# A change to a kernel

A Trainium2 kernel in raw Bass. Each change is traced through the code before it is run; then its result is given, and at the end why.

## The inputs

From the reference program:

~~~python
kernel_name = 'mk_cond_seq_d2_seqx_r4_797be2'
~~~

The reference program's inputs, by name, type and shape:

~~~text
x: float32 [8, 256, 256]
cond_256: float32 [8, 64]
fside_BxS_0: float32 [8, 256]
L0_cond_Wd: float32 [128, 256]
L0_cond_bd: float32 [128]
L0_cond_Wu: float32 [256, 128]
L0_cond_bu: float32 [256]
L0_cond_Wdd: float32 [32768, 64]
L0_cond_bdd: float32 [32768]
L0_cond_Wdu: float32 [32768, 64]
L0_cond_bdu: float32 [32768]
L1_cond_W_t1: float32 [256, 64]
L1_cond_b_t1: float32 [256]
L1_cond_W_t2: float32 [256, 256]
L1_cond_b_t2: float32 [256]
L1_cond_W_c: float32 [1536, 256]
L1_cond_b_c: float32 [1536]
L1_cond_W_qkv: float32 [768, 256]
L1_cond_b_qkv: float32 [768]
L1_cond_W_o: float32 [256, 256]
L1_cond_b_o: float32 [256]
L1_cond_W_f1: float32 [1024, 256]
L1_cond_b_f1: float32 [1024]
L1_cond_W_f2: float32 [256, 1024]
L1_cond_b_f2: float32 [256]
~~~

## The kernel

This version passes the check below. Parts that the changes do not touch are left out, as marked.

~~~python
import concourse.bass as bass
from concourse import mybir
from contextlib import ExitStack
FP32 = mybir.dt.float32
F32R = mybir.dt.float32r
ALU = mybir.AluOpType
ACT = mybir.ActivationFunctionType
AX = mybir.AxisListType
B = 8
P = 256
D = 256
BN = 128
HC = 64
NH, DH = 16, 16
F = 1024
KT = D // 128
TT = P // 128
FT = F // 128
EPS = 1e-5
DELTA_SCALE = 0.1
G, HALF, PP = 2, 2, 4
SET = G * HALF
STK = 3 * DH
MROW = 2 * STK
STACK_DMAS = HALF
STACK_PARTS = ((0, 1, 2), (0, 2, 1))
KH = 2
NCHUNK = 16
CHUNK = 2048
RING = 3
C_BD, C_BT1, C_BT2, C_EMB = 0, 1, 3, 5
C_BC = C_EMB + KT * B
C_BQKV = C_BC + 8 * B
C_BF1 = C_BQKV + 6 * B
C_END = C_BF1 + FT * B
T_G1, T_QB, T_KB, T_VB, T_G2, T_F1 = 0, 2, 4, 6, 8, 10
NPAR = 18
NPAR_A = 6
SM_STEPS = NH // 2 * TT
ST_STEPS = NH
SET_STEPS = ST_STEPS // SET
AHEAD = 2
H2_AT, H2T_AT = 3, 7
S_BANKS = 3
B_Q, B_K, B_V = 1, 2, 0
B_F = B_Q
M0, M1 = 3, 4
VAL = 5
X, Y = 6, 7
F1_BANKS = (Y, X, Y, X)
MAX_BANKS = (M0, M1)
MAX_BANKS_0 = (M0, M1, X, Y)
def build(nc, x_tok, x_feat, cols_in, hbd_in, ident_in, base_in, small_w, wc_in, wqkv_in, wf1_in, wdelta_in,
          wf2_in, wo_in, rows_in, bcrow_in, out):
    ctx = ExitStack()
    with ctx:
        def sb(name, shape, dt=FP32):
            return ctx.enter_context(nc.sbuf_tensor(name, shape, dt))
        def sem(name):
            return ctx.enter_context(nc.semaphore(name))
        wqkv = [sb(f"wqkv_{p}", [128, KT, 3 * D], F32R) for p in ("hi", "lo")]
        wo = [sb(f"wo_{p}", [128, KT, D], F32R) for p in ("hi", "lo")]
        wf1 = [sb(f"wf1_{p}", [128, KT, F], F32R) for p in ("hi", "lo")]
        wf2 = [sb(f"wf2_{p}", [128, FT, D], F32R) for p in ("hi", "lo")]
        k_stack = [sb(f"k_stack{i}", [128, PP, G, P], F32R) for i in range(2)]
        q_stack = [sb(f"q_stack{i}", [128, HALF, PP, G, P], F32R) for i in range(2)]
        ring = sb("ring", [128, RING, CHUNK])
        probs = [ring[:, i, :].rearrange("p (j t q) -> p j t q", j=PP, t=TT) for i in range(2)]
        gelu_f = ring[:, 0, :].rearrange("p (f n) -> p f n", f=FT)
        a2y, h2T_f = [ring[:, 2, i * 512:(i + 1) * 512].rearrange("p (k n) -> p k n", k=KT) for i in (2, 3)]
        x2 = [ring[:, 2, i * 512:(i + 1) * 512].rearrange("p (t n) -> p t n", t=TT) for i in range(2)]
        g_hi = sb("g_hi", [128, FT, P], F32R)
        g_lo = sb("g_lo", [128, FT, P], F32R)
        qk_parts = g_hi[:, :, :].rearrange("p (w h g) n -> p w h g n", w=2, h=2)
        arena = sb("arena", [128, 6656])
# ... lines 76 to 81 left out
        def tile(at):
            return arena[:, at:at + 512].rearrange("p (t n) -> p t n", t=2)
        x_in = [tile(0), tile(512)]
        h1T_f = tile(1024)
# ... lines 86 to 115 left out
        negmaxT = sb("negmaxT", [NH, P], F32R)
# ... lines 117 to 129 left out
        PS = ctx.enter_context(nc.psum_tensor("PS", [128, 8, 512], FP32))
        def bank(n):
            return PS[:, n, :]
        qk_scr = nc.dram_tensor("qk_scr", (2, HALF * PP, 3, DH, G * P), FP32).ap()
        a_scr = nc.dram_tensor("a_scr", (B, 2 * D), FP32).ap()
        x1_scr = nc.dram_tensor("x1_scr", (B, P, D), FP32).ap()
# ... lines 136 to 142 left out
        (pe_cond, act_cond, dve_cond, w_hi, w_lo, init_done, pool_init, ones_set) = map(sem, (
            "pe_cond", "act_cond", "dve_cond", "w_hi", "w_lo", "init_done", "pool_init",
            "ones_set"))
        (xb_ready, wd_ready, pa_ready, pt_ready, down_done, relu_ready, up_done, x1_ready, st1_ready, rs1_ready,
         h1_ready, h1tr_done, h1T_hi, h1T_lo, q_done, q_hi, q_lo, k_done, k_hi, k_lo, v_done, v_ready) = map(sem, (
            "xb_ready", "wd_ready", "pa_ready", "pt_ready", "down_done", "relu_ready", "up_done", "x1_ready",
            "st1_ready", "rs1_ready", "h1_ready", "h1tr_done", "h1T_hi", "h1T_lo", "q_done", "q_hi", "q_lo",
            "k_done", "k_hi", "k_lo", "v_done", "v_ready"))
        (q_saved, k_saved, q_stacked, k_stacked, sm_done, sm_read, mtr_done, negmaxT_ready, m_stacked, st_done,
         exp_done, pv_done, o_copied, otr_done, rden_ready, o_ready, ontr_done, oT_hi, oT_lo, wo_done) = map(sem, (
            "q_saved", "k_saved", "q_stacked", "k_stacked", "sm_done", "sm_read", "mtr_done", "negmaxT_ready",
            "m_stacked", "st_done", "exp_done", "pv_done", "o_copied", "otr_done", "rden_ready", "o_ready",
            "ontr_done", "oT_hi", "oT_lo", "wo_done"))
        (abias_ready, x2base_ready, a1o_ready, x2_ready, st2_ready, rs2_ready, h2_ready, x2b_ready, h2tr_done, h2T_hi,
         h2T_lo, f1_done, gelu_done, g_hi_done, g_lo_done, f2_done, a2y_ready, x3_ready, ve1_ready, ve2_ready,
         bns1_ready, bns2_ready) = map(sem, (
            "abias_ready", "x2base_ready", "a1o_ready", "x2_ready", "st2_ready", "rs2_ready", "h2_ready", "x2b_ready",
            "h2tr_done", "h2T_hi", "h2T_lo", "f1_done", "gelu_done", "g_hi_done", "g_lo_done", "f2_done",
            "a2y_ready", "x3_ready", "ve1_ready", "ve2_ready",
            "bns1_ready", "bns2_ready"))
        def nth(b, n, k):
            return b * n + k
        def real(b):
            return not isinstance(b, int) or 0 <= b < B
        def later(b, n=1):
            return not isinstance(b, int) or b >= n
        def bare(i):
            return isinstance(i, int) and i == 1
        def final(b):
            return isinstance(b, int) and b == B - 1
        def each_tile(b):
            return b.unsqueeze(1).to_broadcast([128, TT, D])
        def g2_column(par_, f):
            return par_t[par_][:, T_G2 - NPAR_A + f:T_G2 - NPAR_A + f + 1]
        def vb_column(par_, f):
            return par_t[par_][:, T_VB - NPAR_A + f:T_VB - NPAR_A + f + 1]
        block = ctx.enter_context(nc.Block())
        @block.sync
        def _(sp):
            def load_chunk(n):
                if n >= RING:
                    sp.wait_ge(delta_done, n - RING + 1)
                src = wdelta_in[n] if n < NCHUNK else (wf1_in, wf2_in, wo_in)[n - NCHUNK]
                sp.dma_start(ring[:, n % RING, 0:src.shape[1]], src).then_inc(ld_ring[n % RING], 16)
            def load_front(b, par_):
                if later(b):
                    sp.wait_ge(down_done, nth(b, 1, 0))
                sp.dma_start(xT, x_feat[bass.ds(b, 1)].rearrange("o (k p) n -> p (o k) n", p=128)).then_inc(ld_xT, 16)
                if later(b, 2):
                    sp.wait_ge(x1_saved, nth(b, 16, 0))
                    sp.wait_ge(h1_ready, nth(b, 1, 0))
                sp.dma_start(x_in[par_], x_tok[bass.ds(b, 1)].rearrange("o (t p) n -> p (o t) n", p=128))\
                  .then_inc(ld_x, 16)
            def save_x1(b, par_):
                sp.wait_ge(x1_ready, nth(b, 1, 1))
                sp.dma_start(x1_scr[bass.ds(b, 1)].rearrange("o (t p) n -> p (o t) n", p=128), x_in[par_])\
                  .then_inc(x1_saved, 16)
            def store(b, par_):
                sp.wait_ge(x3_ready, nth(b, 1, 1))
                sp.dma_start(out[bass.ds(b, 1)].rearrange("o (t p) n -> p (o t) n", p=128), x2[par_])\
                  .then_inc(stored, 16)
            def load_residual(b, par_):
                if later(b, 2):
                    sp.wait_ge(stored, nth(b - 1, 16, 0))
                if later(b):
                    sp.wait_ge(x2base_ready, nth(b, 1, 0))
                if not real(b + 2):
# ... lines 210 to 214 left out
            def save_qk(b, w, hi, lo, saved, stacked):
                if later(b):
                    sp.wait_ge(stacked, nth(b, STACK_DMAS * 16, 0))
                first, second, last = STACK_PARTS[w]
                sp.wait_ge(hi, nth(b, 1, 1))
                for part in (first, second):
                    sp.dma_start(qk_scr[w, :, part], qk_parts[:, w, 0].rearrange("p g n -> p (g n)").bitcast(FP32))\
                      .then_inc(saved, 16)
                sp.wait_ge(lo, nth(b, 1, 1))
                sp.dma_start(qk_scr[w, :, last], qk_parts[:, w, 1].rearrange("p g n -> p (g n)").bitcast(FP32))\
                  .then_inc(saved, 16)
            def stack(b, w, dst, saved, done):
                sp.wait_ge(saved, nth(b, 48, 48))
                for half in range(HALF):
                    at = half * STK
                    to = dst[at:at + STK, half] if w == 0 else dst[at:at + STK]
                    sp.dma_start(to.rearrange("r j g n -> r j (g n)").bitcast(FP32),
                                 qk_scr[w, half * PP:(half + 1) * PP].rearrange("j part d n -> (part d) j n"))\
                      .then_inc(done, 16)
            def stack_negmax(b, par_):
                sp.wait_ge(negmaxT_ready, nth(b, 1, 1))
                sp.dma_start(q_stack[par_][MROW:MROW + 1].rearrange("o a j g n -> o (a j g) n").bitcast(FP32),
                             negmaxT[:, :].bitcast(FP32)).then_inc(m_stacked, 16)
            def phase1(i, par_):
                if real(i + 2):
                    load_front(i + 2, par_)
                if real(i + 1):
                    save_qk(i + 1, 0, q_hi, q_lo, q_saved, q_stacked)
                if real(i):
                    stack_negmax(i, par_)
                if real(i + 1):
                    save_qk(i + 1, 1, k_hi, k_lo, k_saved, k_stacked)
                    stack(i + 1, 0, q_stack[1 - par_], q_saved, q_stacked)
                    stack(i + 1, 1, k_stack[1 - par_], k_saved, k_stacked)
            def phase2(i, par_):
                if real(i - 2):
                    store(i - 2, par_)
                if real(i):
                    load_residual(i, par_)
                if real(i + 2):
                    save_x1(i + 2, par_)
# ... lines 256 to 272 left out
            load_front(1, 1)
            for n in range(NCHUNK, NCHUNK + 3):
                load_chunk(n)
            sp.wait_ge(dve_cond, 3)
            sp.dma_start(a_scr, a_sb[:, :]).then_inc(a_saved, 16)
            save_x1(0, 0)
            save_x1(1, 1)
            save_qk(0, 0, q_hi, q_lo, q_saved, q_stacked)
            save_qk(0, 1, k_hi, k_lo, k_saved, k_stacked)
            sp.wait_ge(pool_init, 5)
            stack(0, 0, q_stack[0], q_saved, q_stacked)
            stack(0, 1, k_stack[0], k_saved, k_stacked)
            load_front(2, 0)
            save_qk(1, 0, q_hi, q_lo, q_saved, q_stacked)
            save_qk(1, 1, k_hi, k_lo, k_saved, k_stacked)
            stack(1, 0, q_stack[1], q_saved, q_stacked)
            stack(1, 1, k_stack[1], k_saved, k_stacked)
            stack_negmax(0, 0)
            sp.wait_ge(a_saved, 16)
# ... lines 292 to 304 left out
        def _(pool):
            def rstd(b, st_ready, mv, ve, ve_ready, rs, rs_ready):
                pool.wait_ge(st_ready, nth(b, 1, 1))
                pool.tensor_tensor(ve[:, :], mv[:, :, 1], eps[:, :], ALU.add).then_inc(ve_ready, 1)
                pool.wait_ge(ve_ready, nth(b, 1, 1))
                pool.tensor_tensor(rs[:, :], ve[:, :], neghalf[:, :], ALU.pow).then_inc(rs_ready, 1)
            def biased(b, par_):
                pool.wait_ge(ld_x, nth(b, 16, 16))
                pool.tensor_tensor(x_in[par_], x_in[par_], each_tile(rows[:, 0, :]), ALU.add).then_inc(xb_ready, 1)
            def rstd_front(b):
                rstd(b, st1_ready, mv1, ve1, ve1_ready, rs1, rs1_ready)
            def residual(b, par_):
                if later(b):
                    pool.wait_ge(x2b_ready, nth(b, 1, 0))
                pool.wait_ge(ld_a12, nth(b, 16, 16))
                pool.tensor_tensor(a1bo, a12[par_][:, 0, :], rows[:, 1, :], ALU.mult).then_inc(abias_ready, 1)
                pool.tensor_tensor(a2bf2, a12[par_][:, 1, :], rows[:, 2, :], ALU.mult).then_inc(abias_ready, 1)
                pool.wait_ge(ld_x2, nth(b, 16, 16))
                pool.wait_ge(abias_ready, nth(b, 2, 1))
                pool.tensor_tensor(x2[par_], x2[par_], each_tile(a1bo), ALU.add).then_inc(x2base_ready, 1)
            def residual_end(b, par_):
                rstd(b, st2_ready, mv2, ve2, ve2_ready, rs2, rs2_ready)
                pool.wait_ge(h2_ready, nth(b, 1, 1))
                pool.wait_ge(abias_ready, nth(b, 2, 2))
                pool.tensor_tensor(x2[par_], x2[par_], each_tile(a2bf2), ALU.add).then_inc(x2b_ready, 1)
            def mlp_end(c, par_):
                pool.wait_ge(a2y_ready, nth(c, 1, 1))
                pool.wait_ge(x2b_ready, nth(c, 1, 1))
                pool.tensor_tensor(x2[par_], x2[par_], a2y, ALU.add).then_inc(x3_ready, 1)
            def low(n, lo, whole, hi, ready, lo_ready):
                pool.wait_ge(ready, nth(n, 1, 1))
                pool.tensor_tensor(lo[:, :, :], whole, hi[:, :, :].bitcast(FP32), ALU.subtract).then_inc(lo_ready, 1)
            def phase1(i, par_):
                if real(i + 2):
                    biased(i + 2, par_)
                if real(i - 1):
                    residual(i - 1, 1 - par_)
                if real(i + 2):
                    rstd_front(i + 2)
                if real(i - 1):
                    residual_end(i - 1, 1 - par_)
                    if not final(i - 1):
                        low(i - 1, h2T[1], h2T_f, h2T[0], h2T_f_ready, h2T_lo)
            def phase2(i, par_):
                if real(i - 2) and not final(i - 2):
                    mlp_end(i - 2, par_)
                if real(i + 2):
                    low(i, h1T[1], h1T_f, h1T[0], h1T_f_ready, h1T_lo)
            pool.memset(neghalf[:, :], -0.5).then_inc(pool_init, 1)
            pool.memset(scrap[:, :], 0.0).then_inc(pool_init, 1)
            pool.memset(eps[:, :], EPS).then_inc(pool_init, 1)
            for i in range(2):
                pool.memset(q_stack[i][:, :, :, :, :].bitcast(FP32), 0.0).then_inc(pool_init, 1)
            pool.wait_ge(ld_rows, 16)
            pool.wait_ge(pool_init, 5)
            biased(0, 0)
            biased(1, 1)
            rstd_front(0)
            rstd_front(1)
            for n, w in enumerate((wf1, wf2, wo)):
                size = w[0].shape[1] * w[0].shape[2]
                pool.wait_ge(w_hi, 2 + n)
                pool.tensor_tensor(w[1][:, :, :].rearrange("p k n -> p (k n)"), ring[:, (NCHUNK + n) % RING, 0:size],
                                   w[0][:, :, :].rearrange("p k n -> p (k n)").bitcast(FP32), ALU.subtract)\
# ... lines 369 to 383 left out
        def _(act):
            def relu(b, at):
                act.wait_ge(down_done, nth(b, 1, 1))
                if isinstance(b, int) and b == 1:
                    act.wait_ge(up_done, 1)
                act.activation(downT, PS[:, at, 0:P], ACT.Relu, bias=cols[:, C_BD:C_BD + 1]).then_inc(relu_ready, 1)
            def tiles(out, at, func, column=None, scale=False):
                for f in range(KT):
                    kw = {} if column is None else {"scale" if scale else "bias": column(f)}
                    last = act.activation(out[:, f, :], PS[:, at, f * P:(f + 1) * P], func, **kw)
                return last
            def h1T_high(b, at):
                act.wait_ge(h1tr_done, nth(b, 1, 1))
                act.wait_ge(pa_ready, nth(b, 1, 1))
                tiles(h1T[0], at, ACT.Copy, lambda f: par_a[:, T_G1 + f:T_G1 + f + 1], scale=True).then_inc(h1T_hi, 1)
            def h1T_whole(b, at):
                tiles(h1T_f, at, ACT.Copy, lambda f: par_a[:, T_G1 + f:T_G1 + f + 1], scale=True)\
                    .then_inc(h1T_f_ready, 1)
            def h2T_high(b, par_):
                act.wait_ge(h2tr_done, nth(b, 1, 1))
                outs = ((h2T[0], h2T_hi), (h2T_f, h2T_f_ready))
                for out_, done in outs[:1] if final(b) else outs:
                    tiles(out_, Y, ACT.Copy, lambda f: g2_column(par_, f), scale=True).then_inc(done, 1)
            def q_high(b):
                act.wait_ge(q_done, nth(b, 1, 1))
                if later(b):
                    act.wait_ge(q_saved, nth(b, 48, 0))
                tiles(qk_parts[:, 0, 0], B_Q, ACT.Identity, lambda f: par_a[:, T_QB + f:T_QB + f + 1]).then_inc(q_hi, 1)
            def k_high(b):
                act.wait_ge(k_done, nth(b, 1, 1))
                if later(b):
                    act.wait_ge(k_saved, nth(b, 48, 0))
                tiles(qk_parts[:, 1, 0], B_K, ACT.Identity, lambda f: par_a[:, T_KB + f:T_KB + f + 1]).then_inc(k_hi, 1)
            def copy_v(b, par_):
                act.wait_ge(v_done, nth(b, 1, 1))
                for t in range(TT):
                    last = act.activation(v_aug[par_][:, t, :, 0:DH],
                                          PS[:, B_V, t * D:(t + 1) * D].rearrange("p (h n) -> p h n", n=DH), ACT.Copy)
                last.then_inc(v_ready, 1)
            def copy_negmax(i):
                act.wait_ge(mtr_done, nth(i, 1, 1))
                if later(i):
                    act.wait_ge(m_stacked, nth(i, 16, 0))
                act.activation(negmaxT[:, :], PS[0:NH, X, 0:P], ACT.Copy).then_inc(negmaxT_ready, 1)
            def copy_o(i, pair_):
                act.wait_ge(pv_done, nth(i, SET, 2 * pair_ + 2))
                act.activation(o_aug[:, 2 * pair_:2 * pair_ + 2, :].rearrange("p s n -> p (s n)"), bank(VAL), ACT.Copy)\
                   .then_inc(o_copied, 1)
            def table(func):
                act.activation(scrap[:, 1:2], scrap[:, 0:1], func)
            def gelu(c, par_, m):
                act.wait_ge(f1_done, nth(c, 4, m + 1))
# ... lines 436 to 439 left out
                last.then_inc(gelu_done, 1)
                two = slice(2 * m, 2 * m + 2)
                act.wait_ge(gelu_done, nth(c, 4, m + 1))
                act.activation(g_hi[:, two, :], gelu_f[:, two, :], ACT.Copy).then_inc(g_hi_done, 1)
            def phase1(i, par_):
                b, a, c = i + 1, i - 1, i - 2
                if real(b):
                    q_high(b)
                if real(a):
                    copy_o(a, 1)
                if real(i):
                    copy_negmax(i)
                if real(c):
                    table(ACT.Gelu_apprx_tanh)
                if real(b):
                    k_high(b)
                    copy_v(b, 1 - par_)
                if real(i + 2):
                    relu(i + 2, B_F)
                if real(c) and not real(b):
                    gelu(c, par_, 0)
                if real(a):
                    act.wait_ge(ontr_done, nth(a, 1, 1))
                    act.wait_ge(pt_ready, nth(a, 1, 1))
                    tiles(oT[0], M0, ACT.Identity, lambda f: vb_column(1 - par_, f)).then_inc(oT_hi, 1)
                if real(c):
                    if real(b):
                        act.wait_ge(q_saved, nth(b, 48, 48))
                        gelu(c, par_, 0)
                    gelu(c, par_, 1)
                    if real(b):
                        act.wait_ge(k_saved, nth(b, 48, 48))
                    gelu(c, par_, 2)
                    gelu(c, par_, 3)
                    if real(i):
                        table(ACT.Exp)
                if real(a) and not bare(i):
                    h2T_high(a, 1 - par_)
            def phase2(i, par_):
# ... lines 479 to 483 left out
                for n in range(ST_STEPS):
                    s, j = n // SET_STEPS, n % SET_STEPS
                    act.wait_ge(st_done, nth(i, ST_STEPS, n + 1))
                    if s >= 2 and j == 0:
                        act.wait_ge(pv_done, nth(i, SET, s - 1))
# ... lines 489 to 498 left out
            def copy_delta(n):
                act.wait_ge(delta_done, 2 * n + 2)
                if n >= 2:
                    act.wait_ge(deltaT_done, n - 1)
                act.activation(dtmp[:, n % 2, :], bank(n % 2), ACT.Copy).then_inc(delta_copied, 1)
            def weights_high(n, w):
                act.wait_ge(ld_ring[n % RING], 16 * (n // RING + 1))
                size = w[0].shape[1] * w[0].shape[2]
                act.activation(w[0][:, :, :].rearrange("p k n -> p (k n)"), ring[:, n % RING, 0:size], ACT.Copy)\
                   .then_inc(w_hi, 1)
# ... lines 509 to 527 left out
            k_high(0)
            copy_v(0, 0)
            h1T_high(1, Y)
            weights_high(NCHUNK, wf1)
            q_high(1)
            k_high(1)
            relu(2, B_F)
            weights_high(NCHUNK + 1, wf2)
            weights_high(NCHUNK + 2, wo)
            act.wait_ge(pool_init, 5)
            table(ACT.Exp)
            copy_v(1, 1)
            copy_negmax(0)
            act.wait_ge(w_lo, 4)
            phase2(0, 0)
            phase1(1, 1)
            phase2(1, 1)
            with act.Fori(2, B - 3, 2) as j:
                for u in range(2):
# ... lines 547 to 552 left out
        def _(dve):
            def cut(lo, x, hi):
                return dve.tensor_tensor(lo, x, hi.bitcast(FP32), ALU.subtract)
            def stats(b, x, ready, bn, bn_ready, mv, st_ready):
                dve.wait_ge(ready, nth(b, 1, 1))
# ... lines 558 to 565 left out
            def normalise(b, h, x, mv, rs, rs_ready, h_ready):
                dve.wait_ge(rs_ready, nth(b, 1, 1))
                for t in range(TT):
                    last = dve.tensor_scalar(h[:, t, :], x[:, t, :], mv[:, t, 0:1], rs[:, t:t + 1],
                                             ALU.subtract, ALU.mult)
                last.then_inc(h_ready, 1)
            def low_part(b, hi_ready, lo_ready, lo, hi, at, column, op):
                dve.wait_ge(hi_ready, nth(b, 1, 1))
                for f in range(KT):
                    last = dve.scalar_tensor_tensor(lo[:, f, :], PS[:, at, f * P:(f + 1) * P], column(f),
                                                    hi[:, f, :].bitcast(FP32), op, ALU.subtract)
                last.then_inc(lo_ready, 1)
            def adapter_down(b):
                if later(b):
                    dve.wait_ge(down_done, nth(b, 1, 0))
                dve.tensor_copy(wd_cur, w_ad[:, bass.ds(b, 1), 0:D].rearrange("p o (k n) -> p (o k) n", k=KT))\
                   .then_inc(wd_ready, 1)
            def parameters_a(b):
                if later(b):
                    dve.wait_ge(k_hi, nth(b, 1, 0))
                    dve.wait_ge(k_lo, nth(b, 1, 0))
                dve.tensor_copy(par_a[:, :], par[:, bass.ds(b, 1), 0:NPAR_A].rearrange("p o n -> p (o n)"))\
                   .then_inc(pa_ready, 1)
            def x1_sum(b, par_, at):
                dve.wait_ge(up_done, nth(b, 1, 1))
                dve.wait_ge(xb_ready, nth(b, 1, 1))
                dve.tensor_tensor(x_in[par_], bank(at).rearrange("p (t n) -> p t n", t=TT), x_in[par_], ALU.add)\
                   .then_inc(x1_ready, 1)
            def stats1(b, par_):
                stats(b, x_in[par_], x1_ready, bn1, bns1_ready, mv1, st1_ready)
            def norm1(b, par_):
                if later(b):
                    dve.wait_ge(h1tr_done, nth(b, 1, 0))
                normalise(b, h1, x_in[par_], mv1, rs1, rs1_ready, h1_ready)
            def h1T_low(b, at):
                low_part(b, h1T_hi, h1T_lo, h1T[1], h1T[0], at, lambda f: par_a[:, T_G1 + f:T_G1 + f + 1], ALU.mult)
            def h2T_low(b, par_):
                low_part(b, h2T_hi, h2T_lo, h2T[1], h2T[0], Y, lambda f: g2_column(par_, f), ALU.mult)
            def q_low(b):
                low_part(b, q_hi, q_lo, qk_parts[:, 0, 1], qk_parts[:, 0, 0], B_Q,
                         lambda f: par_a[:, T_QB + f:T_QB + f + 1], ALU.add)
            def k_low(b):
                low_part(b, k_hi, k_lo, qk_parts[:, 1, 1], qk_parts[:, 1, 0], B_K,
                         lambda f: par_a[:, T_KB + f:T_KB + f + 1], ALU.add)
            def o_divided(a, par_):
                dve.wait_ge(otr_done, nth(a, 1, 1))
                o4 = PS[:, M0:M0 + 2, :].rearrange("p t (h n) -> p t h n", n=32)
                dve.reciprocal(rden[:, :, :], o4[:, :, :, DH]).then_inc(rden_ready, 1)
                dve.wait_ge(rden_ready, nth(a, 1, 1))
                for t in range(TT):
                    last = dve.tensor_tensor(o_tok[:, t, :].rearrange("p (h n) -> p h n", n=DH), o4[:, t, :, 0:DH],
                                             rden[:, t, :].unsqueeze(2).to_broadcast([128, NH, DH]), ALU.mult)
                last.then_inc(o_ready, 1)
            def residual(a, par_):
                dve.wait_ge(wo_done, nth(a, 1, 1))
                dve.wait_ge(x2base_ready, nth(a, 1, 1))
                dve.tensor_tensor(h2, bank(M1).rearrange("p (t n) -> p t n", t=TT), each_tile(a12[par_][:, 0, :]), ALU.mult)\
                   .then_inc(a1o_ready, 1)
                dve.wait_ge(a1o_ready, nth(a, 1, 1))
                dve.tensor_tensor(x2[par_], x2[par_], h2, ALU.add).then_inc(x2_ready, 1)
            def gelu_cut(c, m):
                two = slice(2 * m, 2 * m + 2)
                dve.wait_ge(g_hi_done, nth(c, 4, m + 1))
                cut(g_lo[:, two, :], gelu_f[:, two, :], g_hi[:, two, :]).then_inc(g_lo_done, 1)
# ... lines 630 to 639 left out
            def phase1(i, par_):
                b, a, c = i + 1, i - 1, i - 2
                if real(i + 2):
                    adapter_down(i + 2)
                if real(b):
                    q_low(b)
                if real(a):
                    if later(a, 2):
                        dve.wait_ge(gelu_done, nth(a - 1, 4, 0))
                    dve.tensor_copy(par_t[1 - par_][:, :], par[:, bass.ds(a, 1), NPAR_A:NPAR].rearrange("p o n -> p (o n)"))\
                       .then_inc(pt_ready, 1)
                    o_divided(a, 1 - par_)
                if real(b):
                    k_low(b)
                if real(a):
                    low_part(a, oT_hi, oT_lo, oT[1], oT[0], M0, lambda f: vb_column(1 - par_, f), ALU.add)
                if real(i + 2):
                    x1_sum(i + 2, par_, B_F)
                if real(c):
                    gelu_cut(c, 0)
                if real(i + 2):
                    stats1(i + 2, par_)
                if real(a):
                    residual(a, 1 - par_)
                if real(c):
                    gelu_cut(c, 1)
                if real(i + 2):
                    norm1(i + 2, par_)
                if real(a):
                    stats(a, x2[1 - par_], x2_ready, bn2, bns2_ready, mv2, st2_ready)
                if real(c):
                    gelu_cut(c, 2)
                if bare(i):
                    for n in range(AHEAD):
                        row_max(b, n)
                if real(a):
                    normalise(a, h2, x2[1 - par_], mv2, rs2, rs2_ready, h2_ready)
                if real(c):
                    gelu_cut(c, 3)
                if final(a):
                    h2T_low(a, 1 - par_)
                if real(i + 2):
                    parameters_a(i + 2)
                if real(b) and not bare(i):
                    for n in range(AHEAD):
                        row_max(b, n)
            def row_max(b, n, banks=MAX_BANKS):
                s, t, j = n // 4, n // 2 % 2, 2 * (n % 2)
                g, half = s // HALF, s % HALF
                at = half * PP * G + j * G + g
                dve.wait_ge(sm_done, nth(b, SM_STEPS, n + 1))
                dve.tensor_reduce(negmax[:, t, at:at + G + 1:G], bank(banks[n % len(banks)]).rearrange("p (j n) -> p j n", j=2),
                                  AX.X, ALU.max, negate=True).then_inc(sm_read, 1)
            def phase2(i, par_):
                a, c = i - 1, i - 2
                if real(c):
                    mlp_end(c, par_)
                for n in range(AHEAD, SM_STEPS):
                    if real(i + 1):
                        row_max(i + 1, n)
            for i in range(2):
                dve.memset(k_stack[i][MROW:MROW + 1].bitcast(FP32), 1.0).then_inc(ones_set, 1)
            dve.wait_ge(ld_const, 16 * 4)
            dve.wait_ge(pe_cond, 2)
            for f in range(KT):
                last = dve.scalar_tensor_tensor(z2[:, f, :], PS[:, VAL, f * B:(f + 1) * B], cols[:, C_BT2 + f:C_BT2 + f + 1],
                                                cols[:, C_EMB + f * B:C_EMB + (f + 1) * B], ALU.add, ALU.add)
            last.then_inc(dve_cond, 1)
            def add_delta(n):
                w = n // 4
                if n == 0:
# ... lines 711 to 787 left out
        def _(pe):
            def three(out, terms, first=True, last=True, **kw):
                n = len(terms)
                for i, (lhs, rhs) in enumerate(terms):
                    for a, c in ((0, 0), (0, 1), (1, 0)):
                        m = pe.matmul(out, lhs[a], rhs[c], start=first and i == 0 and a == c == 0,
                                      stop=last and i == n - 1 and a == 1, **kw)
                return m
            def pair(x, *at):
                return [p[at] for p in x]
            full = slice(None)
            def down(b, at):
                pe.wait_ge(ld_xT, nth(b, 16, 16))
                pe.wait_ge(wd_ready, nth(b, 1, 1))
                for k in range(KT):
                    m = pe.matmul(PS[:, at, 0:P], wd_cur[:, k, :], xT[:, k, :], start=k == 0, stop=k == KT - 1)
                m.then_inc(down_done, 1)
            def up(b, at):
                pe.wait_ge(relu_ready, nth(b, 1, 1))
                for t in range(TT):
                    m = pe.matmul(PS[:, at, t * D:(t + 1) * D], downT[:, t * 128:(t + 1) * 128],
                                  w_ad[:, bass.ds(b, 1), D:2 * D].rearrange("p o n -> p (o n)"), start=True, stop=True)
                m.then_inc(up_done, 1)
            def transpose4(out, x):
                for f in range(KT):
                    for t in range(TT):
                        m = pe.transpose(out[:, f * P + t * 128:f * P + (t + 1) * 128], x[:, t, f * 128:(f + 1) * 128],
                                         ident[:, :])
                return m
            def h1_transpose(b, at):
                pe.wait_ge(h1_ready, nth(b, 1, 1))
                transpose4(bank(at), h1).then_inc(h1tr_done, 1)
            def h2_transpose(a):
                pe.wait_ge(h2_ready, nth(a, 1, 1))
                transpose4(bank(Y), h2).then_inc(h2tr_done, 1)
            def project_tile(w, at, g):
                c = slice((w * G + g) * 128, (w * G + g + 1) * 128)
                return three(PS[:, at, g * P:(g + 1) * P],
                             [(pair(wqkv, full, k, c), pair(h1T, full, k, full)) for k in range(KT)])
            def project_q():
                project_tile(0, B_Q, 0)
                project_tile(0, B_Q, 1).then_inc(q_done, 1)
            def project_k(between=None):
                project_tile(1, B_K, 0)
                if between is not None:
                    o_transpose(between)
                project_tile(1, B_K, 1).then_inc(k_done, 1)
            def project_v():
                for t in range(TT):
                    c = slice(t * 128, (t + 1) * 128)
                    m = three(PS[:, B_V, t * D:(t + 1) * D],
                              [(pair(h1T, full, k, c), pair(wqkv, full, k, slice(2 * D, 3 * D))) for k in range(KT)])
                m.then_inc(v_done, 1)
            def negmax_transpose(i):
                pe.wait_ge(sm_read, nth(i, SM_STEPS, SM_STEPS))
                for t in range(TT):
                    m = pe.transpose(PS[0:NH, X, t * 128:(t + 1) * 128], negmax[:, t, :], ident[:, :])
                m.then_inc(mtr_done, 1)
            def o_transpose(a):
                pe.wait_ge(o_copied, nth(a, 2, 2))
                for t in range(TT):
                    for s in range(SET):
                        m = pe.transpose(PS[:, M0 + t, s * 128:(s + 1) * 128], o_aug[:, s, t * 128:(t + 1) * 128],
                                         ident[:, :])
                m.then_inc(otr_done, 1)
            def o_back(a):
                pe.wait_ge(o_ready, nth(a, 1, 1))
                transpose4(bank(M0), o_tok).then_inc(ontr_done, 1)
            def project_o(a):
                pe.wait_ge(oT_hi, nth(a, 1, 1))
                pe.wait_ge(oT_lo, nth(a, 1, 1))
                for t in range(TT):
                    c = slice(t * 128, (t + 1) * 128)
                    m = three(PS[:, M1, t * D:(t + 1) * D],
                              [(pair(oT, full, k, c), pair(wo, full, k, full)) for k in range(KT)])
                m.then_inc(wo_done, 1)
            def mlp_in(c, m4):
# ... lines 865 to 869 left out
                for f in range(2):
                    col = slice((2 * m4 + f) * 128, (2 * m4 + f + 1) * 128)
                    m = three(PS[:, F1_BANKS[m4], f * P:(f + 1) * P],
                              [(pair(wf1, full, k, col), pair(h2T, full, k, full)) for k in range(KT)])
                m.then_inc(f1_done, 1)
            def mlp_out(c, a, b, par_):
                for k in range(FT):
                    if k == 6 and real(a):
                        h2_transpose(a)
                    if k == 7 and real(b):
                        for n in range(AHEAD):
                            max_step(b, 1 - par_, n)
                    if k % 2 == 0:
                        pe.wait_ge(g_lo_done, nth(c, 4, k // 2 + 1))
                    for t in range(TT):
                        col = slice(t * 128, (t + 1) * 128)
                        m = three(PS[:, VAL, t * D:(t + 1) * D],
                                  [(pair((g_hi, g_lo), full, k, col), pair(wf2, full, k, full))],
                                  first=k == 0 and t == 0, last=k == FT - 1, skip_group_check=True)
                m.then_inc(f2_done, 1)
            def max_step(b, par_, n, banks=MAX_BANKS):
                s, t, j = n // 4, n // 2 % 2, 2 * (n % 2)
                g, half = s // HALF, s % HALF
                if n == 0:
                    pe.wait_ge(q_stacked, nth(b, STACK_DMAS * 16, STACK_DMAS * 16))
                    pe.wait_ge(k_stacked, nth(b, STACK_DMAS * 16, STACK_DMAS * 16))
                if n == 1 and later(b, 2):
                    pe.wait_ge(a1o_ready, nth(b - 2, 1, 1))
                if n >= len(banks):
                    pe.wait_ge(sm_read, nth(b, SM_STEPS, n - len(banks) + 1))
                for p in range(2):
                    m = pe.matmul(PS[:, banks[n % len(banks)], p * P:(p + 1) * P],
                                  q_stack[par_][0:MROW, half, j + p, g, t * 128:(t + 1) * 128],
                                  k_stack[par_][0:MROW, j + p, g, :], start=True, stop=True)
                m.then_inc(sm_done, 1)
            def score_step(b, par_, n):
                s, j = n // SET_STEPS, n % SET_STEPS
                g, half = s // HALF, s % HALF
                if n >= S_BANKS:
                    pe.wait_ge(exp_done, nth(b, ST_STEPS, n - S_BANKS + 1))
                for t in range(TT):
                    m = pe.matmul(PS[:, n % S_BANKS, t * P:(t + 1) * P],
                                  k_stack[par_][0:MROW + 1, j, g, t * 128:(t + 1) * 128],
                                  q_stack[par_][0:MROW + 1, half, j, g, :], start=True, stop=True)
                m.then_inc(st_done, 1)
            def values(b, par_, s, t):
                if t == 0:
                    pe.wait_ge(exp_done, nth(b, ST_STEPS, SET_STEPS * (s + 1)))
                    if s == 2:
                        pe.wait_ge(o_copied, nth(b, 2, 1))
                for j in range(PP):
                    m = pe.matmul(PS[32 * j:32 * j + 32, VAL, s % 2 * P:(s % 2 + 1) * P],
                                  v_aug[par_][:, t, s * PP + j, :], probs[s % 2][:, j, t, :],
                                  start=t == 0, stop=t == TT - 1)
                if t == TT - 1:
                    m.then_inc(pv_done, 1)
            def phase1(i, par_):
                b, a, c = i + 1, i - 1, i - 2
                if real(b):
                    pe.wait_ge(h1T_hi, nth(b, 1, 1))
                    pe.wait_ge(h1T_lo, nth(b, 1, 1))
                    pe.wait_ge(exp_done, nth(a, ST_STEPS, ST_STEPS - 2))
                    project_q()
                if real(a):
                    values(a, 1 - par_, SET - 1, 0)
                    values(a, 1 - par_, SET - 1, 1)
                if real(i):
                    negmax_transpose(i)
                if real(b):
                    project_k(between=a)
                    project_v()
                elif real(c):
                    mlp_in(c, 0)
                if real(a) and not real(b):
                    o_transpose(a)
                if real(i + 2):
                    pe.wait_ge(q_lo, nth(b, 1, 1))
                    down(i + 2, B_F)
                if real(a) and real(b):
                    o_back(a)
                if real(c) and real(b):
                    mlp_in(c, 0)
                if real(i + 2):
                    up(i + 2, B_F)
                if real(c):
                    if real(i):
                        pe.wait_ge(negmaxT_ready, nth(i, 1, 1))
                    mlp_in(c, 1)
                if real(a) and not real(b):
                    o_back(a)
                    mlp_in(c, 2)
                if real(a):
                    project_o(a)
                if real(c):
                    if real(b) or not real(a):
                        mlp_in(c, 2)
                    mlp_in(c, 3)
                    mlp_out(c, a, b, par_)
                else:
                    if real(a) and not bare(i):
                        h2_transpose(a)
                    if real(b):
                        for n in range(AHEAD):
                            max_step(b, 1 - par_, n)
            def phase2(i, par_):
                a, c = i - 1, i - 2
                if not real(i):
                    if real(a):
                        pe.wait_ge(a2y_ready, nth(c, 1, 1))
                    return
                if real(i + 1):
                    pe.wait_ge(q_lo, nth(i + 1, 1, 1))
                    pe.wait_ge(k_lo, nth(i + 1, 1, 1))
                    pe.wait_ge(v_ready, nth(i + 1, 1, 1))
                if real(i + 2):
                    pe.wait_ge(x1_ready, nth(i + 2, 1, 1))
                pe.wait_ge(m_stacked, nth(i, 16, 16))
                for n in range(ST_STEPS):
                    score_step(i, par_, n)
                    if real(i + 1) and n + AHEAD < SM_STEPS:
                        max_step(i + 1, 1 - par_, n + AHEAD)
                    if n == 1 and real(i + 2):
                        h1_transpose(i + 2, X)
                    if n == H2_AT and bare(i):
                        h2_transpose(a)
                    s, t = (n - 5) // SET_STEPS, (n - 5) % SET_STEPS / 2
                    if n >= 5 and t in (0, 1):
                        if n == 5 and real(c):
                            pe.wait_ge(a2y_ready, nth(c, 1, 1))
                        values(i, par_, s, int(t))
            def delta_chunk(n):
                b2, half = n // 2, n % 2
                pe.wait_ge(ld_ring[n % RING], 16 * (n // RING + 1))
                if half == 0 and b2 >= 2:
                    pe.wait_ge(delta_copied, b2 - 1)
                data = ring[:, n % RING, :].rearrange("p (k j n) -> p k j n", k=KH, j=2)
                for k in range(KH):
                    for j in range(2):
                        at = 32 * (2 * half + j)
                        m = pe.matmul(PS[at:at + 32, b2 % 2, :], hbd[:, k, :], data[:, k, j, :],
                                      start=k == 0, stop=k == KH - 1)
                m.then_inc(delta_done, 1)
            def delta_transpose(n):
                pe.wait_ge(delta_copied, n + 1)
                if n >= 2:
                    pe.wait_ge(delta_ready, n - 1)
                for c in range(4):
                    m = pe.transpose(PS[:, 2 + n % 2, c * 128:(c + 1) * 128], dtmp[:, n % 2, c * 128:(c + 1) * 128],
                                     ident[:, :])
                m.then_inc(deltaT_done, 1)
            def columns(at, tiles, w, x):
                for c in range(tiles):
                    for k in range(KT):
                        m = pe.matmul(PS[:, at, c * B:(c + 1) * B], w[:, k, c * 128:(c + 1) * 128],
                                      x[:, k, :], start=k == 0, stop=k == KT - 1)
                return m
# ... lines 1026 to 1077 left out
            project_k()
            for n in range(SM_STEPS):
                max_step(0, 0, n, MAX_BANKS_0)
                if n == 3:
                    pe.wait_ge(q_lo, 2)
                    down(2, B_F)
                if n == 7:
                    up(2, B_F)
            project_v()
            negmax_transpose(0)
            pe.wait_ge(ones_set, 2)
            pe.wait_ge(dve_cond, 5)
            for n in range(AHEAD):
                max_step(1, 1, n)
            phase2(0, 0)
            pe.wait_ge(w_lo, 4)
            phase1(1, 1)
            phase2(1, 1)
            with pe.Fori(2, B - 3, 2) as j:
                for u in range(2):
# ... lines 1098 to 1102 left out
def kernel(x, cond_256, fside_BxS_0, L0_cond_Wd, L0_cond_bd, L0_cond_Wu, L0_cond_bu, L0_cond_Wdd, L0_cond_bdd,
# ... lines 1104 to 1115 left out
    def by_tile(w):
        return w.reshape(-1, 128, w.shape[1]).transpose(1, 0, 2)
    def column(v, repeat=1):
        return np.repeat(v.reshape(-1, 128).T, repeat, axis=1)
# ... lines 1120 to 1128 left out
    def down_columns(w):
        return w.reshape(BN, KT, 128, -1).transpose(2, 1, 0, 3).reshape(128, 2 * 128, -1)
    def up_columns(w):
        return w.reshape(D, BN, -1).transpose(1, 0, 2)
# ... lines 1133 to 1146 left out
    args = {k: nc.dram_tensor(k, v.shape, mybir.dt.from_np(v.dtype), kind="ExternalInput").ap()
            for k, v in arrays.items()}
    args["out"] = nc.dram_tensor("out", (B, P, D), FP32, kind="ExternalOutput").ap()
# ... lines 1150 to 1153 left out
~~~

## The check

Each version is built for the chip and then run in the instruction-level simulator with its race detector on. The run must end, and the outputs must be finite and agree with the reference within bounds. A version can fail by a data race, a semaphore race, a deadlock, NaN or inf, wrong values, a read of memory that it has not written, or a refusal by the build. The simulator fills memory that was never written with NaN and refuses most reads of bytes that still belong to an earlier tile.

## Change 1, to the kernel above

~~~diff
--- before.py
+++ after.py
@@ -21,7 +21,7 @@
 G, HALF, PP = 2, 2, 4
 SET = G * HALF
 STK = 3 * DH
-MROW = 2 * STK
+HROWS = 128 // HALF
 STACK_DMAS = HALF
 STACK_PARTS = ((0, 1, 2), (0, 2, 1))
 KH = 2
@@ -63,7 +63,7 @@
         wf1 = [sb(f"wf1_{p}", [128, KT, F], F32R) for p in ("hi", "lo")]
         wf2 = [sb(f"wf2_{p}", [128, FT, D], F32R) for p in ("hi", "lo")]
         k_stack = [sb(f"k_stack{i}", [128, PP, G, P], F32R) for i in range(2)]
-        q_stack = [sb(f"q_stack{i}", [128, HALF, PP, G, P], F32R) for i in range(2)]
+        q_stack = [sb(f"q_stack{i}", [128, PP, G, P], F32R) for i in range(2)]
         ring = sb("ring", [128, RING, CHUNK])
         probs = [ring[:, i, :].rearrange("p (j t q) -> p j t q", j=PP, t=TT) for i in range(2)]
         gelu_f = ring[:, 0, :].rearrange("p (f n) -> p f n", f=FT)
@@ -172,6 +172,9 @@
             return isinstance(b, int) and b == B - 1
         def each_tile(b):
             return b.unsqueeze(1).to_broadcast([128, TT, D])
+        def max_heads(n):
+            w = (n + AHEAD) % SM_STEPS
+            return w // SET_STEPS // HALF, w // SET_STEPS % HALF, w // 2 % 2, 2 * (w % 2)
         def g2_column(par_, f):
             return par_t[par_][:, T_G2 - NPAR_A + f:T_G2 - NPAR_A + f + 1]
         def vb_column(par_, f):
@@ -226,15 +229,16 @@
             def stack(b, w, dst, saved, done):
                 sp.wait_ge(saved, nth(b, 48, 48))
                 for half in range(HALF):
-                    at = half * STK
-                    to = dst[at:at + STK, half] if w == 0 else dst[at:at + STK]
-                    sp.dma_start(to.rearrange("r j g n -> r j (g n)").bitcast(FP32),
+                    at = half * HROWS
+                    sp.dma_start(dst[at:at + STK].rearrange("r j g n -> r j (g n)").bitcast(FP32),
                                  qk_scr[w, half * PP:(half + 1) * PP].rearrange("j part d n -> (part d) j n"))\
                       .then_inc(done, 16)
             def stack_negmax(b, par_):
                 sp.wait_ge(negmaxT_ready, nth(b, 1, 1))
-                sp.dma_start(q_stack[par_][MROW:MROW + 1].rearrange("o a j g n -> o (a j g) n").bitcast(FP32),
-                             negmaxT[:, :].bitcast(FP32)).then_inc(m_stacked, 16)
+                for half in range(HALF):
+                    row = half * HROWS + STK
+                    sp.dma_start(q_stack[par_][row:row + 1].rearrange("o j g n -> o (j g) n").bitcast(FP32),
+                                 negmaxT[half * PP * G:(half + 1) * PP * G, :].bitcast(FP32)).then_inc(m_stacked, 16)
             def phase1(i, par_):
                 if real(i + 2):
                     load_front(i + 2, par_)
@@ -279,7 +283,7 @@
             save_x1(1, 1)
             save_qk(0, 0, q_hi, q_lo, q_saved, q_stacked)
             save_qk(0, 1, k_hi, k_lo, k_saved, k_stacked)
-            sp.wait_ge(pool_init, 5)
+            sp.wait_ge(ones_set, 4)
             stack(0, 0, q_stack[0], q_saved, q_stacked)
             stack(0, 1, k_stack[0], k_saved, k_stacked)
             load_front(2, 0)
@@ -353,10 +357,8 @@
             pool.memset(neghalf[:, :], -0.5).then_inc(pool_init, 1)
             pool.memset(scrap[:, :], 0.0).then_inc(pool_init, 1)
             pool.memset(eps[:, :], EPS).then_inc(pool_init, 1)
-            for i in range(2):
-                pool.memset(q_stack[i][:, :, :, :, :].bitcast(FP32), 0.0).then_inc(pool_init, 1)
             pool.wait_ge(ld_rows, 16)
-            pool.wait_ge(pool_init, 5)
+            pool.wait_ge(pool_init, 3)
             biased(0, 0)
             biased(1, 1)
             rstd_front(0)
@@ -423,7 +425,7 @@
             def copy_negmax(i):
                 act.wait_ge(mtr_done, nth(i, 1, 1))
                 if later(i):
-                    act.wait_ge(m_stacked, nth(i, 16, 0))
+                    act.wait_ge(m_stacked, nth(i, STACK_DMAS * 16, 0))
                 act.activation(negmaxT[:, :], PS[0:NH, X, 0:P], ACT.Copy).then_inc(negmaxT_ready, 1)
             def copy_o(i, pair_):
                 act.wait_ge(pv_done, nth(i, SET, 2 * pair_ + 2))
@@ -534,7 +536,7 @@
             relu(2, B_F)
             weights_high(NCHUNK + 1, wf2)
             weights_high(NCHUNK + 2, wo)
-            act.wait_ge(pool_init, 5)
+            act.wait_ge(pool_init, 3)
             table(ACT.Exp)
             copy_v(1, 1)
             copy_negmax(0)
@@ -684,8 +686,7 @@
                     for n in range(AHEAD):
                         row_max(b, n)
             def row_max(b, n, banks=MAX_BANKS):
-                s, t, j = n // 4, n // 2 % 2, 2 * (n % 2)
-                g, half = s // HALF, s % HALF
+                g, half, t, j = max_heads(n)
                 at = half * PP * G + j * G + g
                 dve.wait_ge(sm_done, nth(b, SM_STEPS, n + 1))
                 dve.tensor_reduce(negmax[:, t, at:at + G + 1:G], bank(banks[n % len(banks)]).rearrange("p (j n) -> p j n", j=2),
@@ -698,7 +699,9 @@
                     if real(i + 1):
                         row_max(i + 1, n)
             for i in range(2):
-                dve.memset(k_stack[i][MROW:MROW + 1].bitcast(FP32), 1.0).then_inc(ones_set, 1)
+                for half in range(HALF):
+                    end = (half + 1) * HROWS
+                    dve.memset(k_stack[i][end - 32:end].bitcast(FP32), 1.0).then_inc(ones_set, 1)
             dve.wait_ge(ld_const, 16 * 4)
             dve.wait_ge(pe_cond, 2)
             for f in range(KT):
@@ -887,31 +890,36 @@
                                   [(pair((g_hi, g_lo), full, k, col), pair(wf2, full, k, full))],
                                   first=k == 0 and t == 0, last=k == FT - 1, skip_group_check=True)
                 m.then_inc(f2_done, 1)
+            def half_rows(half, more):
+                return slice(half * HROWS, half * HROWS + STK + more)
+            def max_product(b, par_, n, p, banks=MAX_BANKS):
+                g, half, t, j = max_heads(n)
+                if p == 0:
+                    if n == 0:
+                        pe.wait_ge(q_stacked, nth(b, STACK_DMAS * 16, STACK_DMAS * 16))
+                        pe.wait_ge(k_stacked, nth(b, STACK_DMAS * 16, STACK_DMAS * 16))
+                    if n == 1 and later(b, 2):
+                        pe.wait_ge(a1o_ready, nth(b - 2, 1, 1))
+                    if n >= len(banks):
+                        pe.wait_ge(sm_read, nth(b, SM_STEPS, n - len(banks) + 1))
+                m = pe.matmul(PS[:, banks[n % len(banks)], p * P:(p + 1) * P],
+                              q_stack[par_][half_rows(half, 0), j + p, g, t * 128:(t + 1) * 128],
+                              k_stack[par_][half_rows(half, 0), j + p, g, :], start=True, stop=True)
+                if p == 1:
+                    m.then_inc(sm_done, 1)
             def max_step(b, par_, n, banks=MAX_BANKS):
-                s, t, j = n // 4, n // 2 % 2, 2 * (n % 2)
-                g, half = s // HALF, s % HALF
-                if n == 0:
-                    pe.wait_ge(q_stacked, nth(b, STACK_DMAS * 16, STACK_DMAS * 16))
-                    pe.wait_ge(k_stacked, nth(b, STACK_DMAS * 16, STACK_DMAS * 16))
-                if n == 1 and later(b, 2):
-                    pe.wait_ge(a1o_ready, nth(b - 2, 1, 1))
-                if n >= len(banks):
-                    pe.wait_ge(sm_read, nth(b, SM_STEPS, n - len(banks) + 1))
                 for p in range(2):
-                    m = pe.matmul(PS[:, banks[n % len(banks)], p * P:(p + 1) * P],
-                                  q_stack[par_][0:MROW, half, j + p, g, t * 128:(t + 1) * 128],
-                                  k_stack[par_][0:MROW, j + p, g, :], start=True, stop=True)
-                m.then_inc(sm_done, 1)
-            def score_step(b, par_, n):
+                    max_product(b, par_, n, p, banks)
+            def score_product(b, par_, n, t):
                 s, j = n // SET_STEPS, n % SET_STEPS
                 g, half = s // HALF, s % HALF
-                if n >= S_BANKS:
+                if t == 0 and n >= S_BANKS:
                     pe.wait_ge(exp_done, nth(b, ST_STEPS, n - S_BANKS + 1))
-                for t in range(TT):
-                    m = pe.matmul(PS[:, n % S_BANKS, t * P:(t + 1) * P],
-                                  k_stack[par_][0:MROW + 1, j, g, t * 128:(t + 1) * 128],
-                                  q_stack[par_][0:MROW + 1, half, j, g, :], start=True, stop=True)
-                m.then_inc(st_done, 1)
+                m = pe.matmul(PS[:, n % S_BANKS, t * P:(t + 1) * P],
+                              k_stack[par_][half_rows(half, 1), j, g, t * 128:(t + 1) * 128],
+                              q_stack[par_][half_rows(half, 1), j, g, :], start=True, stop=True)
+                if t == 1:
+                    m.then_inc(st_done, 1)
             def values(b, par_, s, t):
                 if t == 0:
                     pe.wait_ge(exp_done, nth(b, ST_STEPS, SET_STEPS * (s + 1)))
@@ -983,11 +991,12 @@
                     pe.wait_ge(v_ready, nth(i + 1, 1, 1))
                 if real(i + 2):
                     pe.wait_ge(x1_ready, nth(i + 2, 1, 1))
-                pe.wait_ge(m_stacked, nth(i, 16, 16))
+                pe.wait_ge(m_stacked, nth(i, STACK_DMAS * 16, STACK_DMAS * 16))
                 for n in range(ST_STEPS):
-                    score_step(i, par_, n)
-                    if real(i + 1) and n + AHEAD < SM_STEPS:
-                        max_step(i + 1, 1 - par_, n + AHEAD)
+                    for p in range(2):
+                        score_product(i, par_, n, p)
+                        if real(i + 1) and n + AHEAD < SM_STEPS:
+                            max_product(i + 1, 1 - par_, n + AHEAD, p)
                     if n == 1 and real(i + 2):
                         h1_transpose(i + 2, X)
                     if n == H2_AT and bare(i):
@@ -1085,7 +1094,7 @@
                     up(2, B_F)
             project_v()
             negmax_transpose(0)
-            pe.wait_ge(ones_set, 2)
+            pe.wait_ge(ones_set, 4)
             pe.wait_ge(dve_cond, 5)
             for n in range(AHEAD):
                 max_step(1, 1, n)
~~~

### Trace

1. Hunks in order.
- `MROW` goes; `HROWS = 64`.
- `q_stack` becomes [128, PP, G, P].
- `max_heads(n)` rotates the max step: w = (n+2)%16.
- `stack`: both q and k go to rows 0..47 and 64..111.
- `stack_negmax`: two DMAs, rows 48 and 112, each `m_stacked` +16.
- SP waits `ones_set` 4 instead of `pool_init` 5.
- Pool memsets of `q_stack` removed; Pool and ACT wait `pool_init` 3.
- `copy_negmax` waits `m_stacked` 32·i.
- `row_max` uses `max_heads`.
- DVE memsets `k_stack[i]` rows 32..63 and 96..127 to 1.0, four increments of `ones_set`.
- `half_rows`, `max_product`, `score_product` replace the step bodies.
- PE `phase2` waits `m_stacked` 32(i+1) and interleaves score and max products.
- PE waits `ones_set` 4.

2. Is every row read written first? Max products read rows 0..47 or 64..111 of both stacks, all from `stack`. Score products also read row 48 or 112: q has it from `stack_negmax`, k from the memsets over 32..63 and 96..127. The removed zero fill served only the zero-padded rows of the old 96-row max products and 97-row score products, and those rows are no longer read.

3. The memsets overlap the stack DMAs on rows 32..47 and 96..111. `sp.wait_ge(ones_set, 4)` stands before the first `stack(0, ...)` and SP issues both parities after it, so the DMA data lands over the ones. The four memsets cover disjoint bytes, and 4 is the full count. They open the printed DVE prologue with no wait, so no cycle forms. PE reads row 48 after `pe.wait_ge(ones_set, 4)`.

4. Waits that go with the removed block: SP's `pool_init` 5 (replaced), Pool's and ACT's (now 3). Three increments remain: `neghalf`, `scrap`, `eps`. A further `pool_init` or `m_stacked` wait could sit in omitted lines; add_delta, gelu, kernel, load_residual, mlp_end, mlp_in, phase2 and stats are partly left out and are not guessed at.

5. `m_stacked` counts. Batch 0 adds 32; PE waits 32 for i=0, 128 for i=3, 256 for i=7. ACT `copy_negmax(1)` waits 32, so both reads of `negmaxT` for batch 0 have ended before the overwrite. Can batch i+1's DMAs fill batch i's count? They issue after `negmaxT_ready` i+2, which follows ACT's wait on 32(i+1). Both waits fall on whole pairs, the two DMAs of a pair being counted together.

6. Index mapping. `at = half*8 + j*2 + g`, slice `at:at+3:2` gives heads j and j+1. n=0: w=2, g=0, half=0, t=1, j=0. n=7: w=9, g=1, half=0, t=0, j=2. n=14: w=0, (0,0,0,0); n=15: w=1, j=2. w covers 0..15 once, and PE and DVE share the function. `negmaxT[half*8:(half+1)*8]` has row j*2+g, matching `"o (j g) n"` of row 48 or 112: 8×256 elements each side. The values are consistent.

7. Operand legality. lhsT and rhs both start at partition 0 or 64, with 48 or 49 rows. The Trainium skill, "TensorE: Matmul & The Clock Gate", asks that the tile row match the operands' start at 0/32/64/96, which holds. Whether float32r operands may use a row tile at 64, the Trainium skill does not say; that stays an open build risk. The memsets start on quadrants 1 and 3 with 32 partitions. SBUF shrinks by 8 KiB per `q_stack`.

8. New hazard: products now run in two row tiles, rows 0.. and rows 64... The Trainium skill, "PSUM — Partial Sum Buffer", warns that different row tiles may not access one bank together and that software must synchronise them. Which writes to one bank change row tile?

9. Interleave in `phase2`. Score n has half (n//4)%2, bank n%3 in {0,1,2}. Its neighbour is max step n+2, w=(n+4)%16, half ((n+4)//4)%2, the other half, bank 3 or 4. n=0: score rows 0.. into bank 0, max rows 64.. into bank 3. n=13: score half 1 into bank 1, max 15 (w=1, half 0) into bank 4. The neighbours never share a bank.

10. Same bank, change of half, score side. Score 4 (half 1) writes bank 1 after score 1 (half 0). `pe.wait_ge(exp_done, ... n - S_BANKS + 1)` = 2 at t=0 follows the exp, which waits `st_done` 2 on score 1's last matmul. Max side: step 2 (half 1) writes bank 3 after step 0 (half 0), with `sm_read` 1 waited at p=0, which follows `sm_done` 1. Both products of one step share a half.

11. First writes without such waits. Where batches i+1 and i+2 exist, scores 0..2 (half 0, banks 0..2) follow projections, behind `q_lo`, `k_lo`, `v_ready`, `x1_ready` (for i=6 without `x1_ready`); for i=7 there are no projections, and `values(6, ., 3, 0)` has waited `exp_done` 16. Max steps 0 and 1 have w=2,3, half 0. In the passing code these were row-0 products too, but with 96 rows; now 48 rows, a different tile size against earlier full writers of banks 3 and 4. Step 1 waits `a1o_ready` for b≥2. Step 0 into M0 follows `o_back`, and `project_o` waited `oT_hi`/`oT_lo`, which follow `ontr_done`. Ordered.

12. Prologue with `MAX_BANKS_0` (3,4,6,7). Halves by n: 0,1→0; 2..5→1; 6..9→0; 10..13→1; 14,15→0. For n≥4 the `sm_read` n−3 wait orders the bank's earlier step. Steps 2 and 3 now write X and Y from rows 64.. with no wait of their own; the earlier writers (such as the transpose into Y read by `h1T_high(1, Y)`) are in omitted lines. Their readers needed ordering already. After the loop `negmax_transpose(0)` writes X behind `sm_read` 16. `max_step(1, 1, 0..1)` reuses banks 3 and 4 after the same wait.

13. End of a phase. Max 14 and 15 into banks 3 and 4, then `o_transpose` into M0, M1 in the next `phase1`: `negmax_transpose(i)` waits `sm_read` 16 first. Scores 13, 14, 15 are half 1 in banks 1, 2, 0. `project_q` into bank 1 waits `exp_done` 14, covering score 13. `project_k` (bank 2) and `project_v` (bank 0) follow `values(a, ., 3, 0)`, which waits `exp_done` 16. For b=1 the writes come from the prologue instead.

14. Overwrite of stacks. The new row-48/112 DMA for batch i into parity i%2 comes after `negmaxT_ready`, hence after PE's `negmax_transpose(i)`, whose completion follows score steps of batch i−2 since matmuls complete in program order. It touches rows the max products and `stack` do not. `stack` keeps its waits through `q_saved`/`k_saved`, which follow `project_q` of the later batch. The wait thresholds and order of max steps on PE are unchanged, `sm_done` and `st_done` still count one per step, and the `sm_read` wait that now comes between a score step's two products is for a max step already issued, whose `row_max` waits for `sm_done` and not for that score, so no deadlock arises.

15. No fault is found in the printed lines. The riskiest new access is a half-1 product into a bank last written from half 0, closed by `pe.wait_ge(sm_read, nth(b, SM_STEPS, n - len(banks) + 1))` and the `exp_done` wait. Remaining risks, in order: a build refusal of float32r row tiles at 64, then a bank conflict flagged at prologue steps 2 and 3. The forecast is a pass.

Verdict before the run: it passes the check (chance of passing: 72 in 100).

### Result

The version passed the check.

## Why change 1 passed

A near version failed with a data race:

~~~text
RaceCondition: Serialization hazard (Pool instruction with Q7 core 2 writing SBUF partitions 32-47 then Pool instruction with Q7 core 0 writing SBUF partitions 32-47): the earlier instruction is Pool instruction #7 and engine Pool is only synchronized with Pool instructions through #4 when the current instruction issues; two Q7 cores both reading, or both writing, the same 16 SBUF partitions at the same time can corrupt data and hang the Pool engine (seen on trn2 hardware). Make the Pool engine wait for the earlier instruction's completion before it issues the current one.
Earlier instruction:
[cut]
~~~

From that version to this one:

~~~diff
--- before.py
+++ after.py
@@ -358,8 +358,4 @@
             pool.memset(scrap[:, :], 0.0).then_inc(pool_init, 1)
             pool.memset(eps[:, :], EPS).then_inc(pool_init, 1)
-            for i in range(2):
-                for half in range(HALF):
-                    end = (half + 1) * HROWS
-                    pool.memset(k_stack[i][end - 32:end].bitcast(FP32), 1.0).then_inc(ones_set, 1)
             pool.wait_ge(ld_rows, 16)
             pool.wait_ge(pool_init, 3)
@@ -703,4 +699,8 @@
                     if real(i + 1):
                         row_max(i + 1, n)
+            for i in range(2):
+                for half in range(HALF):
+                    end = (half + 1) * HROWS
+                    dve.memset(k_stack[i][end - 32:end].bitcast(FP32), 1.0).then_inc(ones_set, 1)
             dve.wait_ge(ld_const, 16 * 4)
             dve.wait_ge(pe_cond, 2)
~~~

The weak place is the ones fill of `k_stack`. The memsets of `k_stack[i][end - 32:end]` cover rows 32..63 and 96..127, so they start away from partition 0 and overlap the `stack` DMAs on rows 32..47 and 96..111. Two things hold it: `sp.wait_ge(ones_set, 4)` before the first `stack`, and the `dve.` in `dve.memset(k_stack[i][end - 32:end]...)`.

The near version issued these four memsets on Pool, straight after the `neghalf`, `scrap` and `eps` memsets, with no wait between. The rule stands in the message: two Q7 cores writing the same 16 partitions at once can corrupt data and hang Pool. Cores are counted from the operand's start partition, so a memset starting at 32 puts core 0 on partitions 32-47, while a memset starting at 0 puts core 2 there. The message names no lines, but of the lines that differ only the memsets of rows 32..63 put core 0 there, and the earlier write from partition 0 is one of the three memsets before them; which one is not shown, and their shapes are not printed. The Trainium skill, "GPSIMD Engine Reference", states that consecutive Pool instructions form no barrier between Q7 cores.

On DVE no Q7 core is involved. The Pool memsets of the original kernel were likewise unwaited, but `q_stack[i][:, ...]` started at 0, so each core kept its partitions. The row tiles at 64 passed in the simulator; on the chip they are not run.

The trace in hindsight. Steps 2 and 3 decided it: rows 48 and 112 have writers, and `ones_set` 4 orders the memsets before `stack`. Steps 9, 10 and 13 closed the row-tile banks. Step 7 noted the starts at quadrants 1 and 3 but never asked why they are safe on DVE and hazardous on Pool, the fault of the near version.

Steps 10 (the exp body), 12 (prologue writers of X and Y) and 14 (the loop bodies that call the phases for later batches) rested partly on left-out lines. The result settles, for build and simulator only, step 7's doubt on float32r at row 64 and step 12's doubt on prologue banks.

To carry over. When a change adds a memset or compute op whose start partition is not 0, check its engine: on Pool the Q7 cores count from the start partition, so an unwaited Pool neighbour with another start can put two cores on the same 16 partitions, even on different tensors.
